# A change to a kernel

A Trainium2 kernel in raw Bass. Each change is traced through the code before it is run; then its result is given, and at the end why.

## The inputs

From the reference program:

~~~python
kernel_name = 'mk_flamingo_gated_d2_seqx_r4_2cb2d4'
~~~

The reference program's inputs, by name, type and shape:

~~~text
x: float32 [4, 512, 512]
ctx_512: float32 [4, 512, 128]
g_xattn: float32 [2]
g_ffn: float32 [2]
L0_xattn_W_k: float32 [128, 128]
L0_xattn_b_k: float32 [128]
L0_xattn_ln_gamma: float32 [512]
L0_xattn_ln_beta: float32 [512]
L0_ffn_w1: float32 [2048, 512]
L0_ffn_b1: float32 [2048]
L0_ffn_ln_g: float32 [2048]
L0_ffn_ln_b: float32 [2048]
L0_ffn_w2: float32 [512, 2048]
L0_ffn_b2: float32 [512]
L1_xattn_q_norm_w: float32 [512]
L1_xattn_k_norm_w: float32 [128]
L1_xattn_w_out: float32 [512, 512]
L1_ffn_gate_w: float32 [2816, 512]
L1_ffn_down_w: float32 [512, 1408]
L1_ffn_gate_norm_w: float32 [512]
L1_ffn_down_norm_w: float32 [1408]
~~~

## The kernel

This version passes the check below. Parts that the changes do not touch are left out, as marked.

~~~python
import concourse.bass as bass
from concourse import mybir
from contextlib import ExitStack
P = 128
BATCH, SEQ, DIM = 4, 512, 512
TILES = SEQ // P
CH = DIM // P
CTX = 128
INNER = 2048
IC = INNER // P
INTER = 1408
NC1 = INTER // P
# ... lines 13 to 23 left out
class Tally:
# ... lines 25 to 31 left out
    def value(self):
        at = self.base + self.k
        return at if self.turn is None else self.turn * self.per + at
# ... lines 35 to 394 left out
def ffn0(nc, a, ph, sb, ps, sem, g):
# ... lines 396 to 399 left out
    HALF = INNER // 2
# ... lines 401 to 440 left out
    with nc.Block() as block:
# ... lines 442 to 454 left out
        def _(dve):
# ... lines 456 to 469 left out
            def quantised(p):
# ... lines 471 to 473 left out
                at = n % 4
# ... lines 475 to 489 left out
                small.mark(nc.vector.tensor_scalar(xq[:, at:at + 2, 0:DIM], xc[:], -MAGIC, None, ALU.add))
# ... lines 491 to 494 left out
                term = xq[:, at:at + 2, DIM:].rearrange("p t (w j) -> p t w j", j=HD)
# ... lines 496 to 701 left out
        def _(pe):
# ... lines 703 to 705 left out
                pe.wait_ge(xq_ready, n + 1)
                if n >= 1:
                    pe.wait_ge(xqT_ready, n)
                for c in range(CH + 1):
                    last = nc.tensor.transpose(t1_ps[:, c * P:(c + 1) * P], xq[:, n % 4, c * P:(c + 1) * P], ident_b[:])
                last.then_inc(xqt_done, 1)
            def up(n, k):
                if not valid(n):
                    return
                if k == 0:
                    pe.wait_ge(xqT_ready, n + 1)
                if n >= 1:
                    pe.wait_ge(silu_done, 2 * n + k - 1)
                for m in range(2):
                    at = k * HALF + m * DIM
                    for c in range(CH):
                        nc.tensor.matmul(up_ps[k][:, m * DIM:(m + 1) * DIM], xqT[:, n % 4, c, :],
                                         w1q[:, c, at:at + DIM], start=(c == 0), stop=False)
                    last = nc.tensor.matmul(up_ps[k][:, m * DIM:(m + 1) * DIM], xqT[:, n % 4, CH, :],
                                            b1x[:, at:at + DIM], start=False, stop=True)
                last.then_inc(up_done, 1)
            def turn_hidden(n, k):
                if not valid(n):
                    return
                if k == 0:
                    pe.wait_ge(q2_ready, n + 1)
                if n >= 1:
                    pe.wait_ge((first_turned, second_turned)[k], n)
                for c in range(IC // 2):
                    at = k * HALF + c * P
                    last = nc.tensor.transpose(t2_ps[k][:, c * P:(c + 1) * P], q2[:, n % 2, at:at + P], ident_b[:])
                last.then_inc(q2t_done, 1)
            def down(n, k):
                if not valid(n):
                    return
                if k == 0 and n >= 1:
                    pe.wait_ge(y_read, n)
                pe.wait_ge((first_turned, second_turned)[k], n + 1)
                for c in range(k * IC // 2, (k + 1) * IC // 2):
                    last = nc.tensor.matmul(y_ps[:], q2T[:, n % 2, c, :], w2q[:, c, :], start=(c == 0), stop=(c == IC - 1))
                if k == 1:
                    last.then_inc(y_done, 1)
            pe.wait_ge(g["b1x_loaded"], 16 * 9)
            turn_inputs(0)
            turn_inputs(1)
            up(0, 0)
            up(0, 1)
            for p in range(PAIRS + 1):
                n = 2 * p
                up(n + 1, 0)
                turn_hidden(n - 2, 0)
                turn_hidden(n - 2, 1)
                up(n + 1, 1)
                down(n - 2, 0)
                turn_hidden(n - 1, 0)
                down(n - 2, 1)
                turn_inputs(n + 2)
                turn_inputs(n + 3)
                up(n + 2, 0)
                up(n + 2, 1)
                turn_hidden(n - 1, 1)
                down(n - 1, 0)
                down(n - 1, 1)
def xattn1(nc, a, ph, sb, ps, sem, g):
    EPS = 1e-5
    xs, ident, ident_b, ident_h, ones, gate4, minus_half = (
        g["xs"], g["ident"], g["ident_b"], g["ident_h"], g["ones"], g["gate4"], g["minus_half"])
    gateq, downq, w1_scale = g["gateq"], g["downq"], g["w1_scale"]
    cos, ssin, qw, kw, maskf, kctx, const_loaded = (
        g["cos"], g["ssin"], g["qw"], g["kw"], g["maskf"], g["kctx"], g["const_loaded"])
    AUG, FULL = 3 * HD, 3 * HD + 2
    ONE_PAIR = (1.0 + 15.0 / 8192.0) / 128.0
    QUERY_UNITS = [(0, 0, 4), (1, 0, 2), (1, 2, 2)] + [(i, n, 1) for i in (2, 3) for n in range(GROUP)]
    KEY_UNITS = [(k, n, 1) for k in (0, 1) for n in range(GROUP)] + [(2, 0, 2), (2, 2, 2), (3, 0, 4)]
    PER = len(QUERY_UNITS)
    GROUPS = BATCH * KV_HEADS
    UNITS = GROUPS * PER
    SPAN = KV_HEADS * PER
    ROWS_AT = (PER + 1, PER + 2)
    LAG = PER + 4
# ... lines 786 to 792 stand in the diff
    TURNED = 2
    SUM_AT, SUM_EVERY, QUANT_AT, QUANT_EVERY = 4, 6, 86, 7
    def t(name, shape, dt=fp32):
        return sb("c_" + name, shape, dt, ph)
    def s(name):
        return sem("c_" + name, ph)
    values = [g["vctx"], t("values1", [P, TILES, CTX])]
    woT = t("woT", [P, CH, DIM])
    mask = t("mask", [P, P], bf16)
    pattern = t("pattern", [P, TILES, HD])
    chosen = t("chosen", [P, TILES, P])
    bn, mv, vq, cq = t("bn", [P, TILES, 6]), t("mv", [P, TILES, 2]), t("vq", [P, TILES]), t("cq", [P, TILES])
    ksq, kss, vk, ck = t("ksq", [P, TILES, CTX]), t("kss", [P, TILES]), t("vk", [P, TILES]), t("ck", [P, TILES])
    xk, xw, turned, xsin = t("xk", [P, TILES, CTX]), t("xw", [P, DIM]), t("turned", [P, TURNED, DIM]), t("xsin", [P, DIM])
    ksin = xsin[:].rearrange("p (t d) -> p t d", t=TILES)
    kaug = t("kaug", [P, TILES, KV_HEADS, AUG], fp16)
    qaug = t("qaug", [P, TILES, HEADS, AUG], fp16)
    kT = t("kT", [P, 2, KV_HEADS, SEQ], fp16)
    qaT = t("qaT", [P, HEADS, SEQ], fp16)
    nmax = t("nmax", [P, 2, TILES, GROUP])
    nparts = t("nparts", [P, 2, TILES, GROUP, 2], fp16)
    probs = t("probs", [P, 2, CELLS])
    psum = t("psum", [P, GROUP, WIDTH[1]])
    rden = t("rden", [P, P])
    attnT = t("attnT", [P, CH, SEQ])
    stage = t("stage", [P, STAGES, ROOM])
    wabs, wtot, winv = t("wabs", [P, NP]), t("wtot", [P, 2]), t("winv", [P, 2])
    s_ps = [ps(f"c_s{k}", [P, SEQ], where=ph) for k in range(2)]
    e_ps = [ps(f"c_e{k}", [P, SEQ], where=ph) for k in range(3)]
    av_ps, y_ps = ps("c_av", [P, SEQ], where=ph), ps("c_y", [P, SEQ], where=ph)
    tr_ps = ps("c_tr", [P, 2 * SEQ], fp16, ph)
    row_ps = [bank[:].bitcast(fp16) for bank in e_ps]
    den_ps = tr_ps[:].bitcast(fp32)
    out_ps = [y_ps[:], den_ps, y_ps[:], den_ps]
    wo_loaded, kctx_loaded, values_loaded = s("wo_loaded"), s("kctx_loaded"), s("values_loaded")
    setup, psetup, step, pstep = s("setup"), s("pool_setup"), s("dve_step"), s("pool_step")
    vq_ready, cq_ready, vk_ready, ck_ready = s("vq_ready"), s("cq_ready"), s("vk_ready"), s("ck_ready")
    xk_ready, k_ready, khi_ready, khi2_ready, klo_ready = (
        s("xk_ready"), s("k_ready"), s("khi_ready"), s("khi2_ready"), s("klo_ready"))
    xw_ready, qcos_ready, xsin_ready, q_ready, qhi_ready, qlo_ready = (
        s("xw_ready"), s("qcos_ready"), s("xsin_ready"), s("q_ready"), s("qhi_ready"), s("qlo_ready"))
    tr_done, tr_read = s("tr_done"), s("tr_read")
    s_done, max_ready, nparts_ready = s("s_done"), s("max_ready"), s("nparts_ready")
    e_done, e_read, psum_ready = s("e_done"), s("e_read"), s("psum_ready")
    av_done, av_read, den_done, rden_ready, expanded, attn_ready = (
        s("av_done"), s("av_read"), s("den_done"), s("rden_ready"), s("expanded"), s("attn_ready"))
    y_done, y_read = s("y_done"), s("y_read")
    w_loaded = [s(f"w_loaded{k}") for k in range(STAGES)]
    wabs_ready, wtot_ready, wtot_done, w_scale_ready, winv_ready = (
        s("wabs_ready"), s("wtot_ready"), s("wtot_done"), s("w_scale_ready"), s("winv_ready"))
    scaled_ready, clipped, w_ready = s("w_scaled"), s("w_clipped"), s("w_ready")
    def halves(ap, heads):
        return ap.rearrange("p (h s j) -> p h s j", h=heads, s=2)
    def region(slot, k):
        return probs[:, slot, START[k]:START[k] + GROUP * WIDTH[k]].rearrange("p (n q) -> p n q", n=GROUP)
    def group(u):
        return u // PER, u % PER
    def stage_of(m):
        return stage[:, m % STAGES, 0:PIECES[m % NP][3]]
    def target(k):
        kind, c, h, n = PIECES[k]
# ... lines 854 to 867 stand in the diff
        if 0 <= u - LAG < UNITS:
            EXP_FILL[u - LAG] = len(EXP_FILL) + len(ROWS_FILL)
        for k in range(2):
            if u >= ROWS_AT[k] and (u - ROWS_AT[k]) % PER == 0 and (u - ROWS_AT[k]) // PER < GROUPS:
                ROWS_FILL[(u - ROWS_AT[k]) // PER, k] = len(EXP_FILL) + len(ROWS_FILL)
    def exp_of(G, r):
        return EXP_FILL[G * PER + r] + 1
    def TURNED_FOR(G):
        b, grp = G // KV_HEADS, G % KV_HEADS
        return 1 + max(k for k, f in enumerate(TURNS) if f[0] == b and f[1] in (("keys", grp // 2), ("heads", 2 * grp + 1)))
    def TURNS_BEFORE(b):
        return 1 + max(k for k, f in enumerate(TURNS) if f[0] == b - 1)
    def KEYS_BEFORE(b):
        return 1 + max(k for k, f in enumerate(TURNS) if f[0] == b - 1 and f[1][0] == "keys")
    with nc.Block() as block:
        @block.sync
        def _(sp):
            view = a["ctx"].rearrange("b (t p) d -> p b t d", p=P)
            gate = a["gateT"].rearrange("(c p) n -> p c n", p=P)
            down = a["downT"].rearrange("(c p) n -> p c n", p=P)
            def load_piece(m):
                kind, c, h, n = PIECES[m % NP]
                if STAGES <= m < NP + STAGES:
                    sp.wait_ge(wabs_ready, m - STAGES + 1)
                elif m >= NP + STAGES:
                    sp.wait_ge(w_ready, m - STAGES - NP + 1)
                if kind == "gate":
                    sp.dma_start(stage_of(m), gate[:, c, h * INTER:(h + 1) * INTER]).then_inc(w_loaded[m % STAGES], 16)
                else:
                    sp.dma_start(stage_of(m).rearrange("p (c n) -> p c n", n=DIM), down[:, c:h, :]).then_inc(w_loaded[m % STAGES], 16)
            def load_keys(b):
                sp.wait_ge(xk_ready, b)
                sp.dma_start(kctx[:], view[:, b]).then_inc(kctx_loaded, 16)
            def load_values(b):
                if b >= 2:
                    sp.wait_ge(av_done, (b - 1) * KV_HEADS)
                sp.dma_start(values[b % 2][:], view[:, b]).then_inc(values_loaded, 16)
            sp.dma_start(woT[:], a["w_outT"].rearrange("(c p) n -> p c n", p=P)).then_inc(wo_loaded, 16)
            load_values(1)
            load_keys(1)
            for m in range(4):
                load_piece(m)
            load_keys(2)
            for m in range(4, NP - 1):
                load_piece(m)
            load_keys(3)
            load_piece(NP - 1)
            load_piece(NP)
            load_values(2)
            for m in range(NP + 1, NP + 6):
                load_piece(m)
            load_values(3)
            for m in range(NP + 6, 2 * NP):
                load_piece(m)
            sp.dma_start(g["gw"][:], a["gate_w"].rearrange("(o n) -> o n", o=1).broadcast_to([P, DIM])).then_inc(g["vec1_loaded"], 16)
        KEYS, KEYS_SCALED, KEYS_TURNED, KEYS_SPLIT = 2, 5, 8, 18
        STATS = 9
        TURN, EACH, SPLIT = 14, 3, 6
        def at_batch(u, offset):
            b = (u - offset) // SPAN
            return b if (u - offset) % SPAN == 0 else None
        @block.gpsimd
        def _(pool):
            chain = Tally(pstep)
            def keys_scale(b):
                pool.wait_ge(vk_ready, b + 1)
                nc.gpsimd.tensor_tensor(ck[:], vk[:], minus_half[:], ALU.pow).then_inc(ck_ready, 1)
            def queries_scale(b):
                pool.wait_ge(vq_ready, b + 1)
                nc.gpsimd.tensor_tensor(cq[:], vq[:], minus_half[:], ALU.pow).then_inc(cq_ready, 1)
            def turn_keys(b, i):
                if i == 0:
                    pool.wait_ge(xk_ready, b + 1)
                    if b:
                        pool.wait_ge(q_ready, b * TILES)
                table = cos[:, i, :].rearrange("p (o j) -> p o j", o=1).broadcast_to([P, KV_HEADS, HD])
                chain.mark(nc.gpsimd.tensor_tensor(ksq[:, i, :].rearrange("p (h j) -> p h j", j=HD),
                                                   xk[:, i, :].rearrange("p (h j) -> p h j", j=HD), table, ALU.mult))
                for k in range(2):
                    chain.mark(nc.gpsimd.tensor_tensor(
# ... lines 948 to 1001 left out
            for u in range(END):
# ... lines 1003 to 1005 left out
                G, r = group(u - LAG)
# ... lines 1007 to 1009 left out
        def _(dve):
# ... lines 1011 to 1144 left out
            for u in range(END):
# ... lines 1146 to 1149 left out
                G, r = group(u - TOTALLED - 1)
                if r == 0 and 0 <= G < GROUPS:
                    inverse_sums(G)
                G, r = group(u - EXPANDED - 1)
                if r == 0 and 0 <= G < GROUPS:
                    attended(G)
                for i in range(TILES):
                    H, r = group(u - PROJECTED - i - 1)
# ... lines 1158 to 1170 left out
        def _(act):
# ... lines 1172 to 1186 left out
            def turned_out(k, b, what):
                act.wait_ge(tr_done, k + 1)
                kind, at = what
                if kind == "keys":
                    nc.scalar.activation(kT[0:AUG, b % 2, 2 * at:2 * at + 2, :],
                                         tr_ps[0:AUG, :].rearrange("p (h n) -> p h n", h=2), ACT.Copy).then_inc(tr_read, 1)
                else:
                    nc.scalar.activation(qaT[0:AUG, 2 * at:2 * at + 2, :],
# ... lines 1195 to 1201 left out
            def exponentials(u):
# ... lines 1203 to 1210 left out
                at = START[k] + n * WIDTH[k]
                nc.scalar.activation(probs[:, G % 2, at:at + width], e_ps[fill % 3][:, 0:width], ACT.Exp).then_inc(e_read, 1)
# ... lines 1213 to 1234 left out
            for k in range(2, EARLY):
                turned_out(k, *TURNS[k])
            for u in range(END):
                if 0 <= u - LAG < UNITS:
                    exponentials(u - LAG)
# ... lines 1240 to 1243 left out
                G, r = group(u - WEIGHED - TILES)
                if r == 0 and 0 <= G < GROUPS:
                    weighed_out(G)
                for k in range(EARLY, len(TURNS)):
                    if TURN_AT[k] == u:
# ... lines 1249 to 1265 left out
        def _(pe):
# ... lines 1267 to 1271 left out
            def turn(k):
                b, (kind, at) = TURNS[k]
                take("tr", tr_read, k + 1)
                if kind == "keys":
                    pe.wait_ge(klo_ready, b + 1)
                    pe.wait_ge(khi2_ready, b + 1)
                    blocks = [kaug[:, i, h, :] for h in (2 * at, 2 * at + 1) for i in range(TILES)]
                else:
                    pe.wait_ge(qlo_ready, (b + 1) * TILES)
                    blocks = [qaug[:, i, h, :] for h in (2 * at, 2 * at + 1) for i in range(TILES)]
# ... lines 1282 to 1300 left out
            def rows(G, k):
# ... lines 1302 to 1306 left out
                for m in range(2):
                    for i in range(TILES):
                        at = m * SEQ + i * P
                        last = nc.tensor.transpose(row_ps[fill % 3][AUG:FULL, at:at + P], nparts[:, G % 2, i, 2 * k + m, :], ident_h[:])
# ... lines 1311 to 1365 left out
            for k in range(EARLY):
# ... lines 1367 to 1370 left out
            for u in range(END):
                if u < UNITS:
                    scores(u)
                if 0 <= u - LAG < UNITS:
                    shifted(u - LAG)
# ... lines 1376 to 1379 left out
                for k in range(EARLY, len(TURNS)):
                    if TURN_AT[k] == u:
                        turn(k)
                for k in range(TILES):
                    G, r = group(u - WEIGHED - k)
                    if r == 0 and 0 <= G < GROUPS:
                        weigh(G, k)
                G, r = group(u - TOTALLED)
                if r == 0 and 0 <= G < GROUPS:
                    total(G)
                G, r = group(u - EXPANDED)
                if r == 0 and 0 <= G < GROUPS:
                    expand(G)
                for i in range(TILES):
                    G, r = group(u - PROJECTED - i)
# ... lines 1395 to 1400 left out
def ffn1(nc, a, ph, sb, ps, sem, g):
# ... lines 1402 to 1405 left out
    PART = INTER // PARTS
# ... lines 1407 to 1444 left out
    with nc.Block() as block:
# ... lines 1446 to 1647 left out
        def _(pe):
# ... lines 1649 to 1657 left out
            def up(n, i, parts):
# ... lines 1659 to 1662 left out
                for k in parts:
# ... lines 1664 to 1666 left out
                    for half in range(2):
                        at = half * INTER + k * PART
                        for c in range(CH):
                            last = nc.tensor.matmul(gu_ps[k % 2][:, half, 0:PART], xqT[:, i % 2, c, :],
                                                    gateq[:, c, at:at + PART], start=(c == 0), stop=(c == CH - 1))
# ... lines 1672 to 1746 left out
~~~

## The check

Each version is built for the chip and then run in the instruction-level simulator with its race detector on. The run must end, and the outputs must be finite and agree with the reference within bounds. A version can fail by a data race, a semaphore race, a deadlock, NaN or inf, wrong values, a read of memory that it has not written, or a refusal by the build. The simulator fills memory that was never written with NaN and refuses most reads of bytes that still belong to an earlier tile.

## Change 1, to the kernel above

~~~diff
--- before.py
+++ after.py
@@ -786,7 +786,7 @@
     WIDTH = [SEQ - k * P for k in range(TILES)]
     START = [GROUP * sum(WIDTH[:k]) for k in range(TILES)]
     CELLS = GROUP * sum(WIDTH)
-    WEIGHED, TOTALLED, EXPANDED, ATTENDED, PROJECTED = LAG + 11, LAG + 16, LAG + 18, LAG + 19, LAG + 22
+    WEIGHED, TOTALLED, EXPANDED, PROJECTED = LAG + 11, LAG + 17, LAG + 20, LAG + 24
     PIECES = [("gate", k // 2, k % 2, INTER) for k in range(2 * CH)] + [("down", c, min(c + 3, NC1), (min(c + 3, NC1) - c) * DIM)
                                                                     for c in range(0, NC1, 3)]
     NP, GATES, ROOM, STAGES = len(PIECES), 2 * CH, 3 * DIM, 2
@@ -854,14 +854,14 @@
         if kind == "gate":
             return gateq[:, c, h * INTER:(h + 1) * INTER]
         return downq[:, c:h, :].rearrange("p c n -> p (c n)")
-    EARLY = 4
-    KEYS_OUT, HEADS_OUT = (29, 33), (35, 37, 45, 47, 56, 58, 60, 62)
+    KEYS_OUT, HEADS_OUT = (24, 26), (35, 38, 40, 45, 48, 51, 60, 63)
     SUM_END = 82
     FILLS = sorted([(SPAN * (b - 1) + at, b, ("keys", k)) for b in range(BATCH) for k, at in enumerate(KEYS_OUT)]
                    + [(SPAN * (b - 1) + at, b, ("heads", k)) for b in range(BATCH) for k, at in enumerate(HEADS_OUT)],
                    key=lambda f: f[0])
     TURN_AT = [f[0] for f in FILLS]
     TURNS = [f[1:] for f in FILLS]
+    EARLY = sum(at < 0 for at in TURN_AT)
     END = UNITS + LAG + PER + 20
     EXP_FILL, ROWS_FILL = {}, {}
     for u in range(END):
~~~

### Trace

1. Hunks in order.
 - Hunk 1 drops `ATTENDED` and moves `TOTALLED`, `EXPANDED`, `PROJECTED`. This touches the slots of `total`, `expand`, the output projection and their DVE followers, hence `tr_ps`/`den_ps`, `y_ps`, `rden`, `attnT`.
 - Hunk 2 moves `KEYS_OUT` and `HEADS_OUT`, touching `tr_ps`, `kT`, `qaT`, `tr_done`, `tr_read`. `EARLY` becomes a count taken after `TURN_AT`.

2. Numbers. AUG = 3*HD plus two rows fits 128 partitions, and the printed shapes agree with HD 32, KV_HEADS 4, GROUP 4. Then PER = 3 + 8 = 11, SPAN = 44, UNITS = 176, LAG = 15, END = 222. WEIGHED is 26, TOTALLED 31→32, EXPANDED 33→35, PROJECTED 37→39.

3. Does any name dangle? The printed DVE lines use `group(u - EXPANDED - 1)` for `attended`, so `ATTENDED` has no printed reader. `EARLY` is read only in later loops. For b=0 the turn times are -20, -18, -9, -6, -4, 1, 4, 7, 16, 19, so EARLY = 5; the old list also had four negatives, matching its constant 4. ACT runs `for k in range(2, EARLY)` and PE `for k in range(EARLY)`, both continuing with `range(EARLY, len(TURNS))`. Turn 4 runs exactly once on each. ACT's turns 0 and 1 are in lines left out and do not depend on EARLY.

4. Is the index order of turns kept? Batch b ends at 44(b-1)+63 = 44b+19, and batch b+1 starts at 44b+24. Batches stay contiguous, ten turns each, keys first. `TURNED_FOR`, `KEYS_BEFORE` and `TURNS_BEFORE` therefore keep their values.

5. Is `qaT`, with one buffer, overwritten too early? In batch b-1, groups 0..3 are last read by `shifted` at local slots 25, 36, 47, 58. The head turns come at 35/38, 40/45, 48/51, 60/63. In each PE trip `shifted` precedes `turn`, and the Trainium skill's TensorE page says matmuls complete in program order. ACT's copy waits on `tr_done, k + 1`, which covers the reads. Needs are met also: group 1 starts at 11 with turns at -4 and 1; group 2 at 22 with 4 and 7; group 3 at 33 with 16 and 19.

6. `kT[b % 2]`: batch b-2 is last read at 44(b-1)+14, and the new key turn comes at 24.

7. Do earlier key turns outrun their producers? `pe.wait_ge(klo_ready, b + 1)` and the `khi2_ready` wait guard data. Could PE at 24 wait on work a producer reaches only later? KEYS_SPLIT is 18 and both semaphores count once per batch; the split's body is left out. The printed schedule leaves six slots, so no cycle is shown.

8. Shared bank `tr_ps`/`den_ps`. Modulo 44, totals are at 10, 21, 32, 43, expands at 2, 13, 24, 35, and projections 1 and 3 at 29 and 31. Turns at 24 and 35 precede the expand in the same trip. The old schedule had the same meeting at 33, and a turn and projection both at 29. `take("tr", tr_read, k + 1)` names the bank and its release; its body is left out. ACT performs the turn-24 copy in its own trip 24, needing nothing later from PE, so a wait before expand can be met. Turn 26 follows `attended` at DVE trip 25; turn 1 follows `inverse_sums` at trip 44.

9. `attnT`: projection of batch b now runs at 44b+72..75, while ACT's `weighed_out` for the next batch's group 0 is at 44b+74. Is that a new overwrite? Formerly projection 3 was at 73, after `weigh(G, 3)` in that same trip, so the old `av_done` already came before the last projection and could not order it. An explicit wait would have been needed there too; the body is left out. If ACT at 74 waits for projection 3, can PE reach 75? `shifted` at 75 needs a fill three back; no rows fill falls at 74 or 75, and ACT has run `exponentials` for trip 74 before `weighed_out`. DVE reads projection 1 at 74, freeing `den_ps`. No cycle appears.

10. Chain and tail: total 32, inverse 33, expand 35, attended 36, projection 39. The last projection is at 165+39+3 = 207, read at 208, below 222. Probs slot G is rewritten from 11G+37, after the total at 11G+32.

11. `TURNS_BEFORE`: the last turn moves from 18 to 19, and TURN + SPLIT - 1 = 19, so ACT's `query_heads` falls in the same trip, where `turned_out` stands before it.

12. Weighing: no fault is established. The riskiest access is the later projection read of `attnT` beside `weighed_out`; its guard is unseen, but the old order needed one, and the printed order lets PE satisfy it. For `qaT`, `act.wait_ge(tr_done, k + 1)` closes the overwrite. The forecast is a pass, with residual risk of a wait cycle in unseen lines.

Verdict before the run: it passes the check (chance of passing: 77 in 100).

### Result

The version passed the check.

## Why change 1 passed

A near version deadlocked:

~~~text
DeadlockException: Deadlock detected!
simulate(): machine quiescent with 40 timeline(s) still parked — deadlock:
  core 0 I-3036: parked on SemWait { wait: SyncWait { sync_type: semaphore, id: 216, ant_name: Some("c_wabs_ready"), wait_mode: sem_ge_imm, wait_value: Some(1), wait_reg: None }, receive_overhead_ns: 0 }
  core 0 I-3155: parked on SemWait { wait: SyncWait { sync_type: semaphore, id: 183, ant_name: Some("c_vq_ready"), wait_mode: sem_ge_imm, wait_value: Some(2), wait_reg: None }, receive_overhead_ns: 35 }
[cut]
~~~

From that version to this one:

~~~diff
--- before.py
+++ after.py
@@ -787,5 +787,5 @@
     START = [GROUP * sum(WIDTH[:k]) for k in range(TILES)]
     CELLS = GROUP * sum(WIDTH)
-    WEIGHED, TOTALLED, EXPANDED, ATTENDED, PROJECTED = LAG + 11, LAG + 16, LAG + 18, LAG + 19, LAG + 22
+    WEIGHED, TOTALLED, EXPANDED, PROJECTED = LAG + 11, LAG + 17, LAG + 20, LAG + 24
     PIECES = [("gate", k // 2, k % 2, INTER) for k in range(2 * CH)] + [("down", c, min(c + 3, NC1), (min(c + 3, NC1) - c) * DIM)
                                                                     for c in range(0, NC1, 3)]
@@ -855,6 +855,5 @@
             return gateq[:, c, h * INTER:(h + 1) * INTER]
         return downq[:, c:h, :].rearrange("p c n -> p (c n)")
-    EARLY = 4
-    KEYS_OUT, HEADS_OUT = (23, 25), (33, 36, 39, 45, 51, 56, 59, 62)
+    KEYS_OUT, HEADS_OUT = (24, 26), (35, 38, 40, 45, 48, 51, 60, 63)
     SUM_END = 82
     FILLS = sorted([(SPAN * (b - 1) + at, b, ("keys", k)) for b in range(BATCH) for k, at in enumerate(KEYS_OUT)]
@@ -863,4 +862,5 @@
     TURN_AT = [f[0] for f in FILLS]
     TURNS = [f[1:] for f in FILLS]
+    EARLY = sum(at < 0 for at in TURN_AT)
     END = UNITS + LAG + PER + 20
     EXP_FILL, ROWS_FILL = {}, {}
~~~

The place most easily broken is the split of the turns between `for k in range(EARLY)` and `if TURN_AT[k] == u:` inside `for u in range(END)`. Every turn with a negative slot must fall in the first loop, because `u` never equals a negative number. With SPAN 44, the new lists give batch 0 the slots -20, -18, -9, -6, -4, 1, 4, 7, 16, 19. Five are negative, and `EARLY = sum(at < 0 for at in TURN_AT)` gives 5.

The near version kept `EARLY = 4`. Its batch 0 slots are -21, -19, -11, -8, -5, 1, 7, 12, 15, 18, also five negatives. Turn 4, at -5, runs in neither loop on PE or ACT. Turn 5 at slot 1 then finds the count short: ACT's `act.wait_ge(tr_done, k + 1)` asks for 6 when turns 0 to 3 and turn 5 make at most five, and PE's `take("tr", tr_read, k + 1)` likely blocks too, its body being left out.

The message names no turn. It shows `c_vq_ready` waiting for 2 and `c_wabs_ready` for 1, likely downstream stalls: `queries_scale(1)` and `load_piece(2)`. The constant 4 was right in the starting kernel, where only 29, 33, 35 and 37 lie below 44. The rule comes from the code.

On a chip. No chip run of this version is shown, and a pass in the simulator leaves that open.

The trace in hindsight. The forecast was right. Step 3 decided it: it listed the ten slots, counted five negatives, and found that turn 4 runs once on each engine. It also explained why the old constant was 4. Step 12 ranks the `attnT` read as riskiest, whereas the near version failed at the split already closed in step 3. Steps 7, 8, 9 and 11 rest partly on left-out bodies: the key split, `take`, which results share `den_ps`, the guard before `weighed_out`, and the use of `TURNS_BEFORE`. The result settles in the simulator that no cycle or race arises from the later `TOTALLED`, `EXPANDED` and `PROJECTED` slots, and that no needed reader of `ATTENDED` was left behind.

To carry over. When schedule slots move in a kernel that splits work into a prologue counted by a constant and a loop matching slots from zero, recount the negative slots and check that each item is issued exactly once on both the producing and the consuming engine.
